# Head-mixing attention, layer norm and slot-routed expert feed-forward layer

A Trainium2 kernel in raw Bass, and a series of changes to it. Each change is traced through the code, then its result is given.

The kernel runs `B` = 4 batches on five engine programs: sync issues the DMAs, the tensor engine makes projections, scores and outputs in PSUM, and the scalar, vector and gpsimd engines share the elementwise work. Each batch first builds `Q`, `KH`, `KL` and `V` in `NC` = 4 chunks, then walks through attention tiles numbered T. For each tile the two halves of `psS` give a score bound in `nb`, an exponential in `pr` with sums, and a pair of half-precision parts for the next products. Normalisation and routing of earlier rows are interleaved with the tiles, and an expert feed-forward stage closes the batch. Counting semaphores alone order the engines; those listed in `FROM_ONE` start at 1, except `s_F`, which starts at `NC`.

## The inputs

The reference program's inputs, by name, type and shape:

~~~text
L0_attn_x: float32 [4, 2048, 256]
L0_attn_Wqkv: float32 [768, 256]
L0_attn_bqkv: float32 [768]
L0_attn_Wpre: float32 [16, 16]
L0_attn_Wpost: float32 [16, 16]
L0_attn_Wout: float32 [256, 256]
L0_attn_bout: float32 [256]
L0_ffn_ln_gamma: float32 [256]
L0_ffn_ln_beta: float32 [256]
L0_ffn_mu: float32 [256, 16, 16]
L0_ffn_scale: float32 [1]
L0_ffn_w1: float32 [16, 256, 64]
L0_ffn_b1: float32 [16, 64]
L0_ffn_w2: float32 [16, 64, 256]
L0_ffn_b2: float32 [16, 256]
~~~

## The kernel

This version passes the check below. Parts that the changes do not touch are left out, as marked.

~~~python
from contextlib import ExitStack
import math
import concourse.bass as bass
from concourse import mybir
import numpy as np
F32 = mybir.dt.float32
F32R = mybir.dt.float32r
F16 = mybir.dt.float16
I32 = mybir.dt.int32
ALU = mybir.AluOpType
ACT = mybir.ActivationFunctionType
X = mybir.AxisListType.X
P = 128
B, N, DIM = 4, 2048, 256
H, HD = 16, 16
HALF = HD // 2
KT = DIM // P
QI = P // H
HQ = QI // 2
HP = P // 2
TI = 16
NIT = N // (TI * QI)
TG = 8
GI = TG * QI
JT = N // P
NC = 4
CW = N // NC
NP = NC // 2
KQ = 2 * KT
JC = JT // NC
JH = JT // 2
LC = 3
NL = LC * CW
N2 = N // 2
GQ = H // 4
E, S, HID = 16, 16, 64
ES = E * S
EP = E // 2
PSCALE = 1024.0
LIFT = 14
RLIFT = 24
MDROP = PSCALE * 2.0 ** -RLIFT
ASCALE, KSCALE = 256.0, 16.0
SSCALE = 1.0 / (ASCALE * KSCALE)
LN_EPS = 1e-5
NORM_EPS2 = 1e-24
MAGIC = 1597463007.0
LOW = -3.0e38
NEWTON = 3
FIRST = dict(bias=1, y=4, residual=10, root1=(11, 4))
LATER = dict(norm=2, root2=(3, 4), turn_u=5, logits=6, keep=10, weigh=10, combine=10, turn_c=11)
LATER_END = dict(norm=2, root2=(3, 2), turn_u=6, logits=7, keep=8, weigh=8, combine=8, turn_c=9)
WHOLE = dict(bias=1, y=4, residual=5, root1=(6, 2), norm=11, root2=(12, 2), turn_u=13, logits=14, keep=15,
             weigh=15, combine=15, turn_c=15)
def in_work(it):
    if it == NIT:
        return []
    if it == NIT - 1:
        return [(it - 2, LATER_END), (it - 1, WHOLE)]
    return [(r, at) for r, at in ((it - 2, LATER), (it - 1, FIRST)) if r >= 0]
def seq_layer(nc, x, xT, wqk, wv, bqk, bv, wpre, wpost, imask, wout, bout, gamma, beta, mu, scale,
              w1, b1, w2, b2, cos_t, sin_t, ident_d, out):
    ctx = ExitStack()
    with ctx:
        def sb(name, shape, dt=F32):
            return ctx.enter_context(nc.sbuf_tensor(name, shape, dt))
        def sem(name):
            return ctx.enter_context(nc.semaphore(name))
        d_x1 = nc.dram_tensor("d_x1", (B, NIT, P, DIM), F32).ap()
        d_xn = nc.dram_tensor("d_xn", (B, NIT, P, DIM), F32).ap()
        d_lg = nc.dram_tensor("d_lg", (B, NIT, P, ES), F32).ap()
        d_ct = nc.dram_tensor("d_ct", (B, NIT, P, KT, P), F32).ap()
        big = sb("big", [P, JT * H * GI])
        PT = big[:, :].bitcast(F16).rearrange("p (j g s i) -> p j g s i", j=JT, g=H, s=2)
        KH = sb("KH", [P, KQ, NP, CW], F16)
        KL = sb("KL", [P, KQ, NP, CW], F16)
        V = sb("V", [P, JT, H, 2, HD], F16)
        Q = sb("Q", [P, KT, N])
        AX = sb("AX", [P, TG, KQ, 2, P], F16)
# ... lines 80 to 94 left out
        gamma_s = sb("gamma_s", [P, DIM])
        beta_s = sb("beta_s", [P, DIM])
        scale_s = sb("scale_s", [P, 1])
        mu_s = sb("mu_s", [P, KT, ES])
        ident = sb("ident", [P, P])
        ones = sb("ones", [P, P])
        top = sb("top", [P, 2, 2])
        nb = sb("nb", [P, 2, 2])
        sums = sb("sums", [P, 2, 2])
        nm = sb("nm", [P, 2])
        ff = sb("ff", [P, 2, 2])
        ws = sb("ws", [P, 2, 2])
        rc = sb("rc", [P, 2])
# ... lines 108 to 138 left out
        def part(n):
            nonlocal o
            v = big[:, o:o + n]
            o += n
            return v
# ... lines 144 to 155 left out
        XN = part(JT * (DIM + 1)).rearrange("p (r d) -> p r d", r=JT)
        LG = pr[:, :, :].rearrange("p a n -> p (a n)").rearrange("p (r e) -> p r e", r=JT)
        CT = part(JT * ES).rearrange("p (r e) -> p r e", r=JT)
        MB = part(ES)
# ... lines 160 to 162 left out
        SO = part(KT * DIM).rearrange("p (k d) -> p k d", k=KT)
        HB = part(EP * S).rearrange("p (a s) -> p a s", a=EP)
# ... lines 165 to 172 left out
        psS = ctx.enter_context(nc.psum_tensor("psS", [P, NC, CW], F32))
        psP = ctx.enter_context(nc.psum_tensor("psP", [P, 2, CW], F32))
        psO = ctx.enter_context(nc.psum_tensor("psO", [P, CW], F32))
        psM = ctx.enter_context(nc.psum_tensor("psM", [P, CW], F32))
# ... lines 177 to 191 left out
        s_rq = sem("s_rq")
        s_er = sem("s_er")
        s_kp = sem("s_kp")
        s_A = sem("s_A")
        s_ax = [sem(f"s_ax{k}") for k in range(TG)]
        s_S = sem("s_S")
        s_mx = sem("s_mx")
        s_exp = sem("s_exp")
        s_nb = sem("s_nb")
        s_nm = sem("s_nm")
        s_ws = sem("s_ws")
        s_f = sem("s_f")
        s_tot = sem("s_tot")
# ... lines 205 to 237 left out
        s_ld = sem("s_ld")
        s_ldc = sem("s_ldc")
        s_mp = sem("s_mp")
        s_md = sem("s_md")
        s_ma = sem("s_ma")
        s_out = sem("s_out")
        FROM_ONE = [s_A, s_nb, s_nm, s_ws, s_f, s_tot, s_rec, s_r0, s_rp, s_rh, s_rl, s_pl, s_plg, s_D, s_F, s_y, s_mx, s_exp, s_ph,
                    s_mh, s_ml, s_oc, s_CTc, s_t1, s_xb, s_st, s_nw, s_out, s_er]
        block = ctx.enter_context(nc.Block())
        wpost_2 = wpost.rearrange("(p two) g -> p two g", two=2)[:, 0, :]
        imask_2 = imask.rearrange("(p two) i -> p two i", two=2)[:, 0, :]
        CONSTS = [(wpre_s[:, :], wpre), (wpost_s[0:HP, :], wpost_2), (wpost_s[HP:P, :], wpost_2),
                  (imask_s[0:HP, :], imask_2), (imask_s[HP:P, :], imask_2), (bqk_s[:, 0:4], bqk),
                  (bqk_s[0:HP, 4:6], bqk[HP:P, 2:4]), (bqk_s[HP:P, 4:6], bqk[0:HP, 2:4]),
                  (bv_s[:, :], bv), (wout_s[:, :, :], wout), (bout_s[:, :], bout),
                  (gamma_s[:, :], gamma), (beta_s[:, :], beta), (scale_s[:, :], scale),
                  (mu_s[:, :, :], mu), (ident[:, :], ident_d)]
        def apart(e):
            e.sem_inc(s_carry, 1)
        def barrier(e, k):
            e.drain().then_inc(s_gone, 1)
            e.wait_ge(s_gone, 5 * k)
            apart(e)
        LEAD = TG - 1
        NW_DMA = 8 * 16
        NW = 8 * NEWTON + 1
        MP_MAXT, MP_MB, MP_SLOTS = 1, 2, 3
        MP_SIT, MP_H, MP_SO = 4, 5, 6
        MP = 6 + JT
        MD_CM, MD_DG = 1, 2
        MD_MB = 3
        MD_SUB = 4
        MD_REC, MD_SI, MD_SIT, MD_HB, MD_HZ, MD_SO = 9, 10, 11, 12, 13, 14
        MD_ROW = MD_SO
        MD_OUT = MD_ROW + 2 * JT + 1 + 3 + 4 * NEWTON
        MD = MD_OUT + 4
        MA = 6
        @block.sync
        def _(sp):
            for dst, src in CONSTS:
                sp.dma_start(dst, src).then_inc(s_const, 16)
            def tables():
                sp.dma_start(wqk_s, wqk).then_inc(s_w, 16)
                sp.dma_start(wv_s, wv).then_inc(s_w, 16)
                sp.dma_start(cos_s, cos_t).then_inc(s_w, 16)
                sp.dma_start(sin_s, sin_t).then_inc(s_w, 16)
                for half in range(2):
                    rows = slice(half * HP, (half + 1) * HP)
                    for dst, src in ((cosk, cos_t), (sink, sin_t)):
                        by_pair = src[rows, :].rearrange("p (c two n) -> p c two n", c=NP, two=2)
                        sp.dma_start(dst[rows, :, :], by_pair[:, :, half, :]).then_inc(s_w, 16)
            def keys_load(b, c):
                sp.dma_start(xT_s[c % 2], xT[b][:, :, c * CW:(c + 1) * CW]).then_inc(s_xT[c % 2], 16)
# ... lines 291 to 294 left out
            for b in range(B):
# ... lines 296 to 299 left out
                def row_load(r):
                    R = b * NIT + r
                    sp.wait_ge(s_xb, R + 1)
                    sp.dma_start(xr[:, :], x[b][r]).then_inc(s_xr, 16)
                def store_normed(r):
                    R = b * NIT + r
                    sp.wait_ge(s_x1, R + 1)
                    sp.dma_start(d_x1[b][r], x1[:, :]).then_inc(s_st, 16)
                    sp.wait_ge(s_xn, R + 1)
                    sp.dma_start(d_xn[b][r], xn[:, :]).then_inc(s_st, 16)
                def store_routed(r):
                    R = b * NIT + r
                    sp.wait_ge(s_Lc, R + 1)
                    sp.dma_start(d_lg[b][r], lg[:, :]).then_inc(s_st, 16)
                    sp.wait_ge(s_CTc, R + 1 + 1)
                    sp.dma_start(d_ct[b][r], cT[:, :, :]).then_inc(s_st, 16)
                def exchange(it, t):
                    T = (b * NIT + it) * TI + t
                    k8 = t % TG
                    sp.wait_ge(s_A, T * 4 + 4 + 1)
                    for half in range(2):
                        mine, other = slice(half * HP, (half + 1) * HP), slice((1 - half) * HP, (2 - half) * HP)
                        sp.dma_start(AX[mine, k8, KT:KQ, :, :], AX[other, k8, 0:KT, :, :]).then_inc(s_ax[k8], 16)
# ... lines 323 to 338 left out
                last = NIT - 1
                sp.wait_ge(s_A, tiles * 4 + 1)
                sp.dma_start(w1_s, w1).then_inc(s_ld, 16)
                sp.dma_start(w2_s, w2).then_inc(s_ld, 16)
                sp.wait_ge(s_st, (b + 1) * (64 * NIT) - 64 + 1)
                sp.wait_ge(s_pl, tiles * 2 + 1)
                sp.wait_ge(s_plg, tiles + 1)
                sp.dma_start(LG[:, 0:last, :], d_lg[b][0:last].rearrange("r p e -> p r e")).then_inc(s_ld, 16)
                sp.wait_ge(s_F, (b + 1) * (2 * NIT * NC) + NC)
                sp.dma_start(XN[:, 0:last, 0:DIM], d_xn[b][0:last].rearrange("r p d -> p r d")).then_inc(s_ld, 16)
                sp.dma_start(b1_s, b1).then_inc(s_ld, 16)
# ... lines 350 to 352 left out
                R = b * NIT + last
                sp.wait_ge(s_x1, R + 1)
                sp.dma_start(X1[:, last, :], x1[:, :]).then_inc(s_st, 16)
                sp.wait_ge(s_xn, R + 1)
                sp.dma_start(XN[:, last, 0:DIM], xn[:, :]).then_inc(s_st, 16)
                sp.wait_ge(s_Lc, R + 1)
                sp.dma_start(LG[:, last, :], lg[:, :]).then_inc(s_st, 16)
                sp.wait_ge(s_CTc, R + 1 + 1)
                sp.dma_start(CT[:, last, :], cT[:, :, :].rearrange("p k n -> p (k n)")).then_inc(s_st, 16)
                sp.wait_ge(s_S, tiles * 2)
                tables()
                if b + 1 < B:
                    for c in range(2):
                        keys_load(b + 1, c)
                for q in range(4):
                    sp.wait_ge(s_md, b * MD + MD_OUT + q + 1)
                    sp.dma_start(out[b][4 * q:4 * q + 4].rearrange("r p d -> p r d"),
                                 X1[:, 4 * q:4 * q + 4, :]).then_inc(s_out, 16)
            sp.wait_ge(s_out, B * 64 + 1)
            sp.wait_ge(s_w, (B + 1) * NW_DMA)
        @block.gpsimd
        def _(g):
            for s_ in FROM_ONE:
                g.sem_inc(s_, 1)
            g.sem_inc(s_F, NC - 1)
            g.memset(ones[:, :], 1.0).then_inc(s_setup, 1)
            barrier(g, 1)
            with g.Fori(0, B) as b:
                for c in range(NC):
                    n = slice(c * CW, (c + 1) * CW)
                    g.wait_ge(s_w, b * NW_DMA + NW_DMA)
                    g.wait_ge(s_raw, b * (2 * NC) + 2 * c + 2)
                    q0, q1 = raw[c % 2][:, 0, :], raw[c % 2][:, 1, :]
                    base = b * (6 * NC) + 6 * c
                    if c >= 1:
                        g.wait_ge(s_rq, base)
                    g.tensor_tensor(tc, q0, cos_s[:, n], ALU.mult).then_inc(s_rq, 1)
# ... lines 390 to 395 left out
                    g.wait_ge(s_rq, base + 5)
                    g.tensor_tensor(Q[:, 1, n], tc, td, ALU.add).then_inc(s_rq, 1)
                g.wait_ge(s_rq, b * (6 * NC) + 6 * NC)
                g.wait_ge(s_kp, (b + 1) * (4 * NC))
                apart(g)
                def mixq(it, t, fresh):
                    T = (b * NIT + it) * TI + t
                    if not fresh:
                        g.wait_ge(s_S, T * 2 - (TG - 1) * 2)
                    g.wait_ge(s_A, T * 4 + 1)
                    for h in range(2):
                        i0 = it * (TI * QI) + (t * QI + h * HQ)
                        v = at[:, :, h * HP:(h + 1) * HP].rearrange("p k (g i) -> p k g i", g=H)
                        apart(g)
                        g.tensor_tensor(v, Q[:, :, bass.ds(i0, HQ)].unsqueeze(2).broadcast_to([P, KT, H, HQ]),
                                        wpre_q[:, :].unsqueeze(1).unsqueeze(3).broadcast_to([P, KT, H, HQ]),
                                        ALU.mult).then_inc(s_A, 1)
                def mixq_high(it, t):
                    T = (b * NIT + it) * TI + t
                    g.wait_ge(s_A, T * 4 + 2 + 1)
                    apart(g)
                    g.tensor_copy(AX[:, t % TG, 0:KT, 0, :], at[:, :, :]).then_inc(s_A, 1)
                def mixq_low(it, t):
                    T = (b * NIT + it) * TI + t
                    g.wait_ge(s_A, T * 4 + 3 + 1)
                    g.tensor_tensor(AX[:, t % TG, 0:KT, 1, :], at[:, :, :], AX[:, t % TG, 0:KT, 0, :],
                                    ALU.subtract).then_inc(s_A, 1)
                def add_bias(r):
                    R = b * NIT + r
                    g.wait_ge(s_xr, R * 16 + 16)
                    g.wait_ge(s_t1, R + 1)
                    g.tensor_tensor(xb[:, :], xr[:, :], bout_s[:, :], ALU.add).then_inc(s_xb, 1)
                def newton(r, n0, n1, v, y, z, last):
                    R = b * NIT + r
                    for n in range(n0, n1):
# ... lines 431 to 438 left out
                        elif m == 2:
                            apart(g)
                            g.tensor_scalar(z, z, -0.5, 1.5, ALU.mult, ALU.add).then_inc(s_nw, 1)
                        else:
                            g.tensor_tensor(y, y, z, ALU.mult).then_inc(s_nw, 1)
                def root1(r, n0, n1):
                    if n0 == 0 < n1:
                        g.wait_ge(s_seed, b * NIT + r + 1)
                    newton(r, n0, n1, vr[:, :], yr[:, :], zr[:, :], -1)
                def root2(r, n0, n1):
                    if n0 == 0 < n1:
                        g.wait_ge(s_sq, b * NIT + r + 1)
                    newton(r, 4 * NEWTON + n0, 4 * NEWTON + n1, vq[:, :], yq[:, :], zq[:, :], NW - 1)
# ... lines 452 to 466 left out
                def low(T, t, early):
                    g.wait_ge(s_ph, T * 2 + 2 + 1)
                    if not early:
                        g.wait_ge(s_D, (T - 1) * 2 + 1)
                    g.tensor_tensor(pl[:, t % 2, NL:N], pr[:, t % 2, NL:N], ph[:, t % 2, NL:N],
                                    ALU.subtract).then_inc(s_plg, 1)
                def lower_bound(T, t):
                    p = t % 2
                    g.wait_ge(s_nb, T * 2 + 2 + 1)
                    apart(g)
                    g.tensor_scalar(nm[:, p:p + 1], nb[:, p, 0:1], nb[:, p, 1:2], None, ALU.min).then_inc(s_nm, 1)
                def total(T, t):
                    p = t % 2
                    g.wait_ge(s_exp, T * 2 + 2 + 1)
                    g.wait_ge(s_f, T + 1 + 1)
                    g.tensor_tensor(ws[:, p, :], sums[:, p, :], ff[:, p, :], ALU.mult).then_inc(s_ws, 1)
                    g.wait_ge(s_ws, T + 1 + 1)
                    g.tensor_tensor(tot[:, p:p + 1], ws[:, p, 0:1], ws[:, p, 1:2], ALU.add).then_inc(s_tot, 1)
                def weights(T, t):
                    p = t % 2
                    g.wait_ge(s_rec, T + 1 + 1)
                    g.tensor_tensor(rr[:, p, :], ff[:, p, :], rc[:, p:p + 1].broadcast_to([P, 2]), ALU.mult)\
                     .then_inc(s_r0, 1)
                def post(T, t):
                    g.wait_ge(s_r0, T + 1 + 1)
                    g.wait_ge(s_rl, T + 1)
                    apart(g)
                    g.tensor_tensor(rp[:, :, :], rt[:, :].unsqueeze(1).broadcast_to([P, 2, HP]),
                                    rr[:, t % 2, :].unsqueeze(2).broadcast_to([P, 2, HP]), ALU.mult).then_inc(s_rp, 1)
                def post_high(T, t, early):
                    g.wait_ge(s_rp, T + 1 + 1)
                    if not early:
                        g.wait_ge(s_D, (T - 3) * 2 + 1)
                    apart(g)
                    g.tensor_copy(rh[:, t % 4, :, :], rp[:, :, :]).then_inc(s_rh, 1)
                def post_low(T, t):
                    g.wait_ge(s_rh, T + 1 + 1)
                    g.tensor_tensor(rl[:, t % 4, :, :], rp[:, :, :], rh[:, t % 4, :, :],
                                    ALU.subtract).then_inc(s_rl, 1)
                def slot(it, t, first, live=True):
                    T = (b * NIT + it) * TI + t
# ... lines 508 to 548 left out
        def _(a):
            barrier(a, 1)
            with a.Fori(0, B) as b:
                for c in range(NC):
                    if c >= 2:
                        a.wait_ge(s_rq, b * (6 * NC) + 6 * (c - 1))
                    for f in range(2):
                        a.wait_ge(s_q, b * (2 * NC) + 2 * c + f + 1)
                        a.activation(raw[c % 2][:, f, :], psS[:, f, :], ACT.Identity,
                                     bias=bqk_s[:, f:f + 1]).then_inc(s_raw, 1)
                    if c == 0:
                        a.wait_ge(s_out, b * 64 + 1)
                    for h in range(2):
                        n_v = b * (2 * NC) + 2 * c + h
                        a.wait_ge(s_vc, n_v + 1)
                        a.activation(V[:, JC * c + 2 * h:JC * c + 2 * h + 2, :, 0, :], vb[h], ACT.Copy).then_inc(s_vh, 1)
                    for k, kr in enumerate((kr0, kr1)):
                        a.wait_ge(s_rk, b * (4 * NC) + 4 * c + 1 + k)
                        a.activation(KH[:, c % 2 * KT + k, c // 2, :], kr, ACT.Copy,
                                     scale=KSCALE).then_inc(s_kh, 1)
                def bound(T, t, h):
                    p = t % 2
                    a.wait_ge(s_mx, T * 2 + h + 1 + 1)
                    a.activation(nb[:, p, h:h + 1], top[:, p, h:h + 1], ACT.Copy, bias=LIFT * math.log(2.0),
                                 scale=-SSCALE).then_inc(s_nb, 1)
                def exps(T, t, h, early):
                    p = t % 2
                    a.wait_ge(s_nb, T * 2 + h + 1 + 1)
                    if not early:
                        a.wait_ge(s_pl, (T - 2) * 2 + h + 1 + 1)
                        if h == 0:
                            a.wait_ge(s_tot, T - 2 + 1 + 1)
                        else:
                            a.wait_ge(s_plg, T - 2 + 1 + 1)
                    a.activation(pr[:, p, h * N2:(h + 1) * N2], psS[:, 2 * h:2 * h + 2, :].rearrange("p c n -> p (c n)"),
                                 ACT.Exp, bias=nb[:, p, h:h + 1], scale=SSCALE,
                                 accum_out=sums[:, p, h:h + 1]).then_inc(s_exp, 1)
                def factor(T, t, early):
                    p = t % 2
                    a.wait_ge(s_nm, T + 1 + 1)
                    if not early:
                        a.wait_ge(s_r0, T - 2 + 1 + 1)
                    a.activation(ff[:, p, :], nb[:, p, :], ACT.Exp, bias=nm[:, p:p + 1], scale=-1.0).then_inc(s_f, 1)
                def mixed_high(T, t, c, Gd):
                    hf, ih = c // 2, c % 2
                    a.wait_ge(s_D, T * 2 + hf + 1 + 1)
                    if t % TG == 0:
                        a.wait_ge(s_F, Gd * NC + 2 * hf + 2)
                    i0 = (t % TG) * QI + ih * HQ
                    a.activation(PT[:, hf * JH:(hf + 1) * JH, :, 0, i0:i0 + HQ],
                                 psP[:, ih, :].rearrange("p (j g i) -> p j g i", j=JH, g=H),
                                 ACT.Copy, scale=MDROP).then_inc(s_mh, 1)
                def highs(T, t, h, early):
                    cs = slice(h * N2, (h + 1) * N2)
                    a.wait_ge(s_exp, T * 2 + h + 1 + 1)
                    if not early:
                        a.wait_ge(s_D, (T - 2) * 2 + h + 1 + 1)
                    a.activation(ph[:, t % 2, cs], pr[:, t % 2, cs], ACT.Copy).then_inc(s_ph, 1)
                def turn(r):
                    R = b * NIT + r
                    a.wait_ge(s_xuT, R + 1)
                    a.activation(xuT[:, :, :], psM[:, 0:DIM].rearrange("p (k n) -> p k n", k=KT),
                                 ACT.Copy).then_inc(s_xuTc, 1)
                def weigh(r):
                    R = b * NIT + r
                    a.wait_ge(s_nrm, R + 1)
                    a.activation(ew[:, :], lg[:, :], ACT.Exp, bias=nrm[:, 0:1], scale=1.0,
                                 accum_out=es_[:, 0:1]).then_inc(s_E, 1)
                def store_c(r):
                    R = b * NIT + r
                    a.wait_ge(s_CT, R + 1)
                    a.activation(cT[:, :, :], psM[:, 0:ES].rearrange("p (k n) -> p k n", k=KT),
                                 ACT.Copy).then_inc(s_CTc, 1)
                def slot(it, t, first, live=True):
                    T = (b * NIT + it) * TI + t
                    G = (b * NIT + it) * 2
                    early = first and t < 2
                    def mixed(c):
                        if not (first and t < 2):
                            mixed_high(T - 2, (t - 2) % TI, c, G + (t - 2) // TG)
                    mixed(0)
                    mixed(1)
                    if live:
                        bound(T, t, 0)
                        exps(T, t, 0, early)
                        highs(T, t, 0, early)
                    for r, at in in_work(it):
                        if t == at.get("weigh"):
                            weigh(r)
                    mixed(2)
                    mixed(3)
                    if live:
                        bound(T, t, 1)
                        exps(T, t, 1, early)
                        highs(T, t, 1, early)
                        factor(T, t, early)
                    for r, at in in_work(it):
                        if t == at.get("turn_u"):
                            turn(r)
# ... lines 648 to 664 left out
                    a.activation(HDg[rows, :, e2 * S:(e2 + 1) * S], HB[rows, :, :], ACT.Gelu)\
                        .then_inc(s_ma, 1)
                a.wait_ge(s_md, b * MD + MD_OUT)
        @block.vector
        def _(v):
            v.wait_ge(s_const, 16 * len(CONSTS))
            v.tensor_scalar(wout_s[:, :, :], wout_s[:, :, :], 1.0 / PSCALE, None, ALU.mult).then_inc(s_setup, 1)
            v.wait_ge(s_setup, 2)
            v.tensor_scalar(wpre_q[:, :], wpre_s[:, :], ASCALE * float(HD) ** -0.5, None, ALU.mult).then_inc(s_setup, 1)
            v.tensor_tensor(rt[:, :].rearrange("p (g i) -> p g i", g=H),
                            wpost_s[:, :].unsqueeze(2).broadcast_to([P, H, HQ]),
                            imask_s[:, 0:QI:2].unsqueeze(1).broadcast_to([P, H, HQ]), ALU.mult).then_inc(s_setup, 1)
            v.wait_ge(s_setup, 4)
            v.tensor_scalar(rt[:, :], rt[:, :], 2.0 ** RLIFT, None, ALU.mult).then_inc(s_setup, 1)
# ... lines 679 to 684 left out
            v.wait_ge(s_setup, 8)
            v.tensor_scalar(mv_, psM[:, 0:ES], NORM_EPS2, None, ALU.max).then_inc(s_setup, 1)
            n = 9
            def link(ins):
                nonlocal n
                ins.then_inc(s_setup, 1)
                n += 1
                v.wait_ge(s_setup, n)
# ... lines 693 to 702 left out
            with v.Fori(0, B) as b:
                v.memset(colmax[:, :], LOW).then_inc(s_dv, 1)
                for c in range(NC):
                    v.wait_ge(s_w, b * NW_DMA + NW_DMA)
                    base = b * (4 * NC) + 4 * c
                    part, pair = c % 2, c // 2
                    b0, b1_ = bqk_s[:, 2 + 2 * part:3 + 2 * part], bqk_s[:, 3 + 2 * part:4 + 2 * part]
                    def rope():
                        for f, (q0, q1), bias in ((0, (kc0, ks0), b0), (1, (ks1, kc1), b1_)):
                            v.wait_ge(s_k, b * (2 * NC) + 2 * c + f + 1)
                            for dst, tab in (((q0, cosk), (q1, sink)), ((q0, sink), (q1, cosk)))[f]:
                                v.scalar_tensor_tensor(out=dst, in0=psS[:, 2 + f, :], scalar=bias, in1=tab[:, pair, :],
                                                       op0=ALU.add, op1=ALU.mult).then_inc(s_kp, 1)
                        v.wait_ge(s_kp, base + 4)
                        v.tensor_tensor(kr0, kc0, ks1, ALU.subtract).then_inc(s_rk, 1)
                        v.tensor_tensor(kr1, ks0, kc1, ALU.add).then_inc(s_rk, 1)
                    def v_bias():
                        for h in range(2):
                            n_v = b * (2 * NC) + 2 * c + h
                            v.wait_ge(s_v, n_v + 1)
                            if c >= 1:
                                v.wait_ge(s_vl, n_v - 1)
                            v.tensor_tensor(vb[h].rearrange("p j g d -> p j (g d)"),
                                            psP[:, h, :].rearrange("p (j d) -> p j d", j=2),
                                            bv_s[:, :].unsqueeze(1).broadcast_to([P, 2, DIM]),
                                            ALU.add).then_inc(s_vc, 1)
                    for work in ((v_bias, rope), (rope, v_bias))[part]:
                        work()
# ... lines 731 to 735 left out
                    for h in range(2):
                        n_v = b * (2 * NC) + 2 * c + h
                        vh, vl = (V[:, JC * c + 2 * h:JC * c + 2 * h + 2, :, s_, :] for s_ in range(2))
                        v.wait_ge(s_vh, n_v + 1)
                        v.tensor_tensor(vl, vb[h], vh, ALU.subtract).then_inc(s_vl, 1)
                def half_max(T, t, h):
                    v.wait_ge(s_S, T * 2 + h + 1)
                    v.tensor_reduce(top[:, t % 2, h:h + 1], psS[:, 2 * h:2 * h + 2, :].rearrange("p c n -> p (c n)"),
                                    X, ALU.max).then_inc(s_mx, 1)
                def mixed_low(T, t, c):
                    v.wait_ge(s_mh, T * NC + c + 1 + 1)
                    hf, ih = c // 2, c % 2
                    i0 = (t % TG) * QI + ih * HQ
                    js = slice(hf * JH, (hf + 1) * JH)
                    v.scalar_tensor_tensor(out=PT[:, js, :, 1, i0:i0 + HQ],
                                           in0=psP[:, ih, :].rearrange("p (j g i) -> p j g i", j=JH, g=H),
                                           scalar=MDROP, in1=PT[:, js, :, 0, i0:i0 + HQ],
                                           op0=ALU.mult, op1=ALU.subtract).then_inc(s_ml, 1)
                def out_copy(Gd, half, R, part):
                    if part == 0:
                        v.wait_ge(s_F, (Gd + 1) * NC + NC)
                        v.wait_ge(s_y, R + 1)
                    qs = slice(part * GQ // 2, (part + 1) * GQ // 2)
                    ins = v.tensor_reduce(ot[:, qs, half * GI:(half + 1) * GI],
                                          psO[:, qs.start * P:qs.stop * P].rearrange("p (q s i) -> p q i s", s=2, i=GI),
                                          X, ALU.add)
                    ins.then_inc(s_oc, 1)
                def recip(T, t):
                    p = t % 2
                    v.wait_ge(s_tot, T + 1 + 1)
                    v.reciprocal(rc[:, p:p + 1], tot[:, p:p + 1]).then_inc(s_rec, 1)
                def low(T, t, h, early):
                    cs = (slice(0, N2), slice(N2, NL))[h]
                    v.wait_ge(s_ph, T * 2 + h + 1 + 1)
                    if not early:
                        v.wait_ge(s_D, (T - 2) * 2 + h + 1 + 1)
                    v.tensor_tensor(pl[:, t % 2, cs], pr[:, t % 2, cs], ph[:, t % 2, cs], ALU.subtract)\
                        .then_inc(s_pl, 1)
                STEPS = ("stats", "aggr", "var1", "var2", "half1", "centre", "norm2", "squares", "var3", "half2")
                DV = len(STEPS)
                def done(ins):
                    ins.then_inc(s_dv, 1)
                def after(R, step):
                    v.wait_ge(s_dv, R * DV + STEPS.index(step) + 1 + b + 1)
                def residual(r):
                    R = b * NIT + r
                    v.wait_ge(s_y, R + 1 + 1)
                    v.wait_ge(s_xb, R + 1 + 1)
                    v.tensor_tensor(t1[:, :], psM[:, DIM:2 * DIM], xb[:, :], ALU.add).then_inc(s_t1, 1)
                def stats(r):
                    R = b * NIT + r
                    v.wait_ge(s_t1, R + 1 + 1)
                    done(v.bn_stats(st[:, :], t1[:, :]))
                def aggr(r):
                    R = b * NIT + r
                    after(R, "stats")
                    apart(v)
                    done(v.bn_aggr(mv[:, :], st[:, :]))
                def variances(r):
                    R = b * NIT + r
                    after(R, "aggr")
                    done(v.tensor_scalar(vr[:, 0:1], mv[:, 1:2], LN_EPS, None, ALU.add))
                    done(v.tensor_scalar(vr[:, 1:2], mv[:, 1:2], 1.0 + LN_EPS, LN_EPS * LN_EPS,
                                         ALU.mult, ALU.add))
                def halve1(r):
                    R = b * NIT + r
                    after(R, "var2")
                    done(v.tensor_scalar(ir[:, :], vr[:, :].bitcast(I32), 1, None, ALU.logical_shift_right))
                def seed1(r):
                    R = b * NIT + r
                    after(R, "half1")
                    v.tensor_scalar(yr[:, :].bitcast(I32), ir[:, :], -1.0, MAGIC, ALU.mult, ALU.add).then_inc(s_seed, 1)
                def centre(r):
                    done(v.scalar_tensor_tensor(out=t2[:, :], in0=t1[:, :], scalar=mv[:, 0:1], in1=gamma_s[:, :],
                                                op0=ALU.subtract, op1=ALU.mult))
                def norm1(r):
                    R = b * NIT + r
                    v.wait_ge(s_nw, R * NW + 4 * NEWTON + 1)
                    v.wait_ge(s_st, R * 64 + 1)
                    v.tensor_scalar(x1[:, :], t1[:, :], mv[:, 0:1], yr[:, 0:1],
                                    ALU.subtract, ALU.mult).then_inc(s_x1, 1)
                def norm2(r):
                    R = b * NIT + r
                    after(R, "centre")
                    v.scalar_tensor_tensor(out=xn[:, :], in0=t2[:, :], scalar=yr[:, 1:2], in1=beta_s[:, :],
                                           op0=ALU.mult, op1=ALU.add).then_inc(s_xn, 1)
                    v.sem_inc(s_dv, 1)
                def squares(r):
                    R = b * NIT + r
                    v.wait_ge(s_xn, R + 1)
                    done(v.tensor_tensor_reduce(out=t2[:, :], in0=xn[:, :], in1=xn[:, :], scale=1.0,
                                                scalar=0.0, op0=ALU.mult, op1=ALU.add,
                                                accum_out=tt[:, 0:1]))
                def bound(r):
                    R = b * NIT + r
                    after(R, "squares")
                    done(v.tensor_scalar(vq[:, :], tt[:, 0:1], NORM_EPS2, None, ALU.max))
                def halve2(r):
                    R = b * NIT + r
                    after(R, "var3")
                    done(v.tensor_scalar(iq[:, :], vq[:, :].bitcast(I32), 1, None, ALU.logical_shift_right))
                def seed2(r):
                    R = b * NIT + r
                    after(R, "half2")
                    v.tensor_scalar(yq[:, :].bitcast(I32), iq[:, :], -1.0, MAGIC, ALU.mult, ALU.add).then_inc(s_sq, 1)
                def keep(r):
                    R = b * NIT + r
                    v.wait_ge(s_L, R + 1)
                    v.wait_ge(s_nw, R * NW + NW + 1)
                    v.tensor_scalar(lg[:, :], psM[:, 0:ES], zq[:, 0:1], None, ALU.mult).then_inc(s_Lc, 1)
                def row_max(r):
                    R = b * NIT + r
                    v.wait_ge(s_Lc, R + 1)
                    v.tensor_reduce(nrm[:, 0:1], lg[:, :], X, ALU.max, negate=True).then_inc(s_nrm, 1)
                def column(r):
                    v.tensor_tensor(colmax[:, :], colmax[:, :], lg[:, :], ALU.max).then_inc(s_er, 1)
                def esum(r):
                    R = b * NIT + r
                    v.wait_ge(s_E, R + 1)
                    v.reciprocal(er[:, 0:1], es_[:, 0:1]).then_inc(s_er, 1)
                def combine(r):
                    R = b * NIT + r
                    v.wait_ge(s_er, R * 2 + 2 + 1)
                    v.tensor_scalar(ew[:, :], ew[:, :], er[:, 0:1], None, ALU.mult).then_inc(s_C, 1)
                def copied(it, t, first, part):
                    if t % TG == 3 and not (first and t < TG) and it < NIT:
                        out_copy((b * NIT + it) * 2 + t // TG - 1, (t // TG + 1) % 2, b * NIT + it - (1 if t < TG else 0),
                                 part)
# ... lines 864 to 898 left out
                def slot(it, t, first, live=True):
                    T = (b * NIT + it) * TI + t
# ... lines 901 to 979 left out
                def step(ins):
                    nonlocal n
                    ins.then_inc(s_md, 1)
                    n += 1
                    v.wait_ge(s_md, m0 + n)
# ... lines 985 to 999 left out
        def _(pe):
# ... lines 1001 to 1005 left out
            with pe.Fori(0, B) as b:
# ... lines 1007 to 1021 left out
                def queries(c):
                    xc = xT_s[c % 2]
                    pe.wait_ge(s_xT[c % 2], b * (8 * NC) + 16 * (c // 2) + 16)
                    for f in range(2):
                        if c >= 1:
                            pe.wait_ge(s_raw, b * (2 * NC) + 2 * (c - 1) + f + 1)
                        for k in range(KT):
                            mm = pe.matmul(psS[:, f, :], wqk_s[:, k, f * P:(f + 1) * P], xc[:, k, :],
                                           start=k == 0, stop=k == KT - 1)
                        mm.then_inc(s_q, 1)
                def values(c):
                    xc = xT_s[c % 2]
                    for h in range(2):
                        if c >= 1:
                            pe.wait_ge(s_vc, b * (2 * NC) + 2 * (c - 1) + h + 1)
                        for j in range(2):
                            for k in range(KT):
                                j0 = (2 * h + j) * P
                                mm = pe.matmul(psP[:, h, j * DIM:(j + 1) * DIM], xc[:, k, j0:j0 + P],
                                               wv_s[:, k, :], start=k == 0, stop=k == KT - 1)
                        mm.then_inc(s_v, 1)
# ... lines 1043 to 1094 left out
                def y(r):
                    R = b * NIT + r
                    pe.wait_ge(s_oc, R * 4 + 4 + 1)
                    pe.wait_ge(s_t1, R + 1)
                    for q in range(GQ):
                        mm = pe.matmul(psM[:, DIM:2 * DIM], ot[:, q, :], wout_s[:, q, :], start=q == 0, stop=q == GQ - 1)
                    mm.then_inc(s_y, 1)
                def turn_u(r):
                    R = b * NIT + r
                    pe.wait_ge(s_xn, R + 1)
                    pe.wait_ge(s_CTc, R + 1)
                    for k in range(KT):
                        mm = pe.transpose(psM[:, k * P:(k + 1) * P], xn[:, k * P:(k + 1) * P], ident[:, :])
                    mm.then_inc(s_xuT, 1)
                def logits(r):
                    R = b * NIT + r
                    pe.wait_ge(s_xuTc, R + 1)
                    for k in range(KT):
                        mm = pe.matmul(psM[:, 0:ES], xuT[:, k, :], mu_s[:, k, :], start=k == 0, stop=k == KT - 1)
                    mm.then_inc(s_L, 1)
                def turn_c(r):
                    R = b * NIT + r
                    pe.wait_ge(s_C, R + 1)
                    for k in range(KT):
                        mm = pe.transpose(psM[:, k * P:(k + 1) * P], ew[:, k * P:(k + 1) * P], ident[:, :])
                    mm.then_inc(s_CT, 1)
                def slot(it, t, first, live=True):
                    T = (b * NIT + it) * TI + t
# ... lines 1123 to 1125 left out
                    def pieces(*which):
                        if t % TG == 2 and not (first and t < TG):
                            output(T - 2, (b * NIT + it) * 2 + t // TG - 1, which)
# ... lines 1129 to 1206 left out
def _tables():
    inv = (1.0 / np.float32(10000.0) ** (np.arange(0, HD, 2, dtype=np.float32) / np.float32(HD))).astype(np.float32)
    freqs = np.arange(N, dtype=np.float32)[:, None] * inv[None, :]
    both = []
    for f in (np.cos, np.sin):
        t = f(freqs.astype(np.float64)).astype(np.float32).T
        both.append(np.ascontiguousarray(np.tile(t, (H, 1))))
    return both
def kernel(**inputs):
# ... lines 1216 to 1220 left out
    rows = np.concatenate([order, order + HALF, DIM + order, DIM + order + HALF])
    def halves(m):
        return m.reshape(KT, P, -1).transpose(1, 0, 2)
    def wide(v):
        return np.broadcast_to(v.reshape(1, -1), (P, v.size))
    cos_t, sin_t = _tables()
    wo = np.tile(a["attn_Wout"].T.reshape(GQ, 4, 1, HD, DIM).transpose(1, 2, 3, 0, 4), (1, 2, 1, 1, 1))
    wo = wo.reshape(P, GQ, DIM)
    arrays = dict(
        x=a["attn_x"].reshape(B, NIT, P, DIM),
        xT=a["attn_x"].transpose(0, 2, 1).reshape(B, KT, P, N).transpose(0, 2, 1, 3),
        wqk=halves(wq[rows].T), wv=halves(wq[2 * DIM:].T),
        bqk=a["attn_bqkv"][rows].reshape(4, P).T, bv=wide(a["attn_bqkv"][2 * DIM:]),
        wpre=np.repeat(a["attn_Wpre"].T, HALF, axis=0), wpost=np.repeat(a["attn_Wpost"].T, QI, axis=0),
        imask=np.tile(np.eye(QI, dtype=np.float32), (H, 1)),
        wout=wo, bout=wide(a["attn_bout"]), gamma=wide(a["ffn_ln_gamma"]), beta=wide(a["ffn_ln_beta"]),
        mu=halves(a["ffn_mu"].reshape(DIM, ES)), scale=wide(a["ffn_scale"]),
        w1=a["ffn_w1"].transpose(1, 0, 2).reshape(KT, P, E, HID).transpose(1, 0, 2, 3),
        b1=a["ffn_b1"].reshape(EP, P).T, w2=a["ffn_w2"].reshape(EP, P, DIM).transpose(1, 0, 2),
# ... lines 1240 to 1244 left out
    args = {k: nc.dram_tensor("in_" + k, v.shape, F32, kind="ExternalInput").ap() for k, v in arrays.items()}
    out = nc.dram_tensor("out_0", (B, NIT, P, DIM), F32, kind="ExternalOutput").ap()
# ... lines 1247 to 1250 left out
~~~

## The check

Each version is built for the chip and then run in the instruction-level simulator with its race detector on. The run must end, and the outputs must be finite and agree with the reference within bounds. A version can fail by a data race (a PSUM bank conflict among them), a semaphore race, a deadlock, NaN or inf, wrong values, a read of memory that it has not written, or a refusal by the build. The simulator fills memory that was never written with NaN and refuses most reads of bytes that still belong to an earlier tile.

## Change 1, to the kernel above

~~~diff
--- before.py
+++ after.py
@@ -98,7 +98,8 @@
         mu_s = sb("mu_s", [P, KT, ES])
         ident = sb("ident", [P, P])
         ones = sb("ones", [P, P])
-        top = sb("top", [P, 2, 2])
+        lift = sb("lift", [P, 1])
+        spare = sb("spare", [P, N2], F16)
         nb = sb("nb", [P, 2, 2])
         sums = sb("sums", [P, 2, 2])
         nm = sb("nm", [P, 2])
@@ -195,7 +196,6 @@
         s_A = sem("s_A")
         s_ax = [sem(f"s_ax{k}") for k in range(TG)]
         s_S = sem("s_S")
-        s_mx = sem("s_mx")
         s_exp = sem("s_exp")
         s_nb = sem("s_nb")
         s_nm = sem("s_nm")
@@ -241,7 +241,7 @@
         s_md = sem("s_md")
         s_ma = sem("s_ma")
         s_out = sem("s_out")
-        FROM_ONE = [s_A, s_nb, s_nm, s_ws, s_f, s_tot, s_rec, s_r0, s_rp, s_rh, s_rl, s_pl, s_plg, s_D, s_F, s_y, s_mx, s_exp, s_ph,
+        FROM_ONE = [s_A, s_nb, s_nm, s_ws, s_f, s_tot, s_rec, s_r0, s_rp, s_rh, s_rl, s_pl, s_plg, s_D, s_F, s_y, s_exp, s_ph,
                     s_mh, s_ml, s_oc, s_CTc, s_t1, s_xb, s_st, s_nw, s_out, s_er]
         block = ctx.enter_context(nc.Block())
         wpost_2 = wpost.rearrange("(p two) g -> p two g", two=2)[:, 0, :]
@@ -566,11 +566,6 @@
                         a.wait_ge(s_rk, b * (4 * NC) + 4 * c + 1 + k)
                         a.activation(KH[:, c % 2 * KT + k, c // 2, :], kr, ACT.Copy,
                                      scale=KSCALE).then_inc(s_kh, 1)
-                def bound(T, t, h):
-                    p = t % 2
-                    a.wait_ge(s_mx, T * 2 + h + 1 + 1)
-                    a.activation(nb[:, p, h:h + 1], top[:, p, h:h + 1], ACT.Copy, bias=LIFT * math.log(2.0),
-                                 scale=-SSCALE).then_inc(s_nb, 1)
                 def exps(T, t, h, early):
                     p = t % 2
                     a.wait_ge(s_nb, T * 2 + h + 1 + 1)
@@ -629,7 +624,6 @@
                     mixed(0)
                     mixed(1)
                     if live:
-                        bound(T, t, 0)
                         exps(T, t, 0, early)
                         highs(T, t, 0, early)
                     for r, at in in_work(it):
@@ -638,7 +632,6 @@
                     mixed(2)
                     mixed(3)
                     if live:
-                        bound(T, t, 1)
                         exps(T, t, 1, early)
                         highs(T, t, 1, early)
                         factor(T, t, early)
@@ -668,6 +661,7 @@
         @block.vector
         def _(v):
             v.wait_ge(s_const, 16 * len(CONSTS))
+            v.memset(lift[:, :], -LIFT * math.log(2.0) / SSCALE)
             v.tensor_scalar(wout_s[:, :, :], wout_s[:, :, :], 1.0 / PSCALE, None, ALU.mult).then_inc(s_setup, 1)
             v.wait_ge(s_setup, 2)
             v.tensor_scalar(wpre_q[:, :], wpre_s[:, :], ASCALE * float(HD) ** -0.5, None, ALU.mult).then_inc(s_setup, 1)
@@ -740,8 +734,12 @@
                         v.tensor_tensor(vl, vb[h], vh, ALU.subtract).then_inc(s_vl, 1)
                 def half_max(T, t, h):
                     v.wait_ge(s_S, T * 2 + h + 1)
-                    v.tensor_reduce(top[:, t % 2, h:h + 1], psS[:, 2 * h:2 * h + 2, :].rearrange("p c n -> p (c n)"),
-                                    X, ALU.max).then_inc(s_mx, 1)
+                    v.wait_ge(s_nb, T * 2 + h + 1)
+                    apart(v)
+                    v.tensor_tensor_reduce(out=spare[:, :], in0=psS[:, 2 * h:2 * h + 2, :].rearrange("p c n -> p (c n)"),
+                                           in1=lift[:, 0:1].broadcast_to([P, N2]), scale=-SSCALE, scalar=-LOW,
+                                           op0=ALU.add, op1=ALU.min,
+                                           accum_out=nb[:, t % 2, h:h + 1]).then_inc(s_nb, 1)
                 def mixed_low(T, t, c):
                     v.wait_ge(s_mh, T * NC + c + 1 + 1)
                     hf, ih = c // 2, c % 2
~~~

The change replaces the `tensor_reduce` into `top` and the scalar-engine `bound` with one vector `tensor_tensor_reduce` that writes `nb` directly, using `lift` and a scratch output `spare`. Two things are to be checked: whether each `nb` slot is rewritten only after its readers two tiles earlier have finished, and whether the minimum taken with `lift` and `-SSCALE` equals the bound that `exps` expects.

`nb` is indexed by `t % 2`, so tile T rewrites the slot of tile T - 2. That slot is read by `exps` and `factor` on the scalar engine and by `lower_bound` on gpsimd. `factor` waits `s_nm, T + 1 + 1`, hence follows `lower_bound`, and the scalar `slot` issues `factor(T - 2)` before `exps(T - 1)` in a strict FIFO queue. `half_max` waits on `s_S`. `psS` holds one tile, so those scores overwrite the banks that `exps(T - 1, h)` reads, an order the kernel above already needs and the diff leaves alone. Every reader is done by then.

`s_nb` starts at 1 and gains two per tile, so the wait for `T * 2 + h + 1` covers every earlier half and orders `spare`.

`lift` holds -14·ln 2·4096 and `SSCALE` is 1/4096. The reduction adds `lift`, multiplies by `-SSCALE` and takes the minimum from a seed of 3.0e38: 14·ln 2 - max/4096, up to rounding what `ACT.Copy` made of `top`. The `lift` memset precedes the `wout_s` scaling that `v.wait_ge(s_setup, 2)` awaits.

Verdict: it passes the check.

Result: the version passed the check.

## Change 2, to the kernel above

~~~diff
--- before.py
+++ after.py
@@ -247,8 +247,7 @@
         wpost_2 = wpost.rearrange("(p two) g -> p two g", two=2)[:, 0, :]
         imask_2 = imask.rearrange("(p two) i -> p two i", two=2)[:, 0, :]
         CONSTS = [(wpre_s[:, :], wpre), (wpost_s[0:HP, :], wpost_2), (wpost_s[HP:P, :], wpost_2),
-                  (imask_s[0:HP, :], imask_2), (imask_s[HP:P, :], imask_2), (bqk_s[:, 0:4], bqk),
-                  (bqk_s[0:HP, 4:6], bqk[HP:P, 2:4]), (bqk_s[HP:P, 4:6], bqk[0:HP, 2:4]),
+                  (imask_s[0:HP, :], imask_2), (imask_s[HP:P, :], imask_2), (bqk_s[:, :], bqk),
                   (bv_s[:, :], bv), (wout_s[:, :, :], wout), (bout_s[:, :], bout),
                   (gamma_s[:, :], gamma), (beta_s[:, :], beta), (scale_s[:, :], scale),
                   (mu_s[:, :, :], mu), (ident[:, :], ident_d)]
@@ -1224,13 +1223,15 @@
     def wide(v):
         return np.broadcast_to(v.reshape(1, -1), (P, v.size))
     cos_t, sin_t = _tables()
+    bqk = a["attn_bqkv"][rows].reshape(4, P).T
+    bqk = np.concatenate([bqk, np.roll(bqk[:, 2:], HP, axis=0)], axis=1)
     wo = np.tile(a["attn_Wout"].T.reshape(GQ, 4, 1, HD, DIM).transpose(1, 2, 3, 0, 4), (1, 2, 1, 1, 1))
     wo = wo.reshape(P, GQ, DIM)
     arrays = dict(
         x=a["attn_x"].reshape(B, NIT, P, DIM),
         xT=a["attn_x"].transpose(0, 2, 1).reshape(B, KT, P, N).transpose(0, 2, 1, 3),
         wqk=halves(wq[rows].T), wv=halves(wq[2 * DIM:].T),
-        bqk=a["attn_bqkv"][rows].reshape(4, P).T, bv=wide(a["attn_bqkv"][2 * DIM:]),
+        bqk=bqk, bv=wide(a["attn_bqkv"][2 * DIM:]),
         wpre=np.repeat(a["attn_Wpre"].T, HALF, axis=0), wpost=np.repeat(a["attn_Wpost"].T, QI, axis=0),
         imask=np.tile(np.eye(QI, dtype=np.float32), (H, 1)),
         wout=wo, bout=wide(a["attn_bout"]), gamma=wide(a["ffn_ln_gamma"]), beta=wide(a["ffn_ln_beta"]),
~~~

The change builds the six-column `bqk` array on the host and loads `bqk_s` with one DMA in place of three. Two things are to be checked: whether `np.roll` by `HP` puts the same values into columns 4 and 5 as the two half-swapped loads did, and whether every wait on `s_const` matches the shorter `CONSTS` list.

The two dropped loads wrote `bqk_s[0:HP, 4:6]` from rows 64 to 127 of columns 2 and 3, and `bqk_s[HP:P, 4:6]` from rows 0 to 63. `np.roll(bqk[:, 2:], HP, axis=0)` moves row p to row (p + 64) mod 128, so rows 0 to 63 receive rows 64 to 127 and the other half receives rows 0 to 63. Concatenation along axis 1 puts these behind the original four columns. The input tensor takes its size from `v.shape`, so `in_bqk` becomes 128 by 6, and `rope` finds the same biases at columns 4 and 5 when `part` is 1.

`CONSTS` had 16 entries and now has 14. The sync loop `for dst, src in CONSTS` adds 16 for each, for a total of 224. The printed wait is `v.wait_ge(s_const, 16 * len(CONSTS))`, which is computed from the same list and also gives 224. That is the full sum of all loads, so it is reached only when every one has landed, the wider `bqk_s` load included.

Verdict: it passes the check.

Result: the version passed the check.

## Change 3, on top of change 1

~~~diff
--- before.py
+++ after.py
@@ -734,7 +734,6 @@
                         v.tensor_tensor(vl, vb[h], vh, ALU.subtract).then_inc(s_vl, 1)
                 def half_max(T, t, h):
                     v.wait_ge(s_S, T * 2 + h + 1)
-                    v.wait_ge(s_nb, T * 2 + h + 1)
                     apart(v)
                     v.tensor_tensor_reduce(out=spare[:, :], in0=psS[:, 2 * h:2 * h + 2, :].rearrange("p c n -> p (c n)"),
                                            in1=lift[:, 0:1].broadcast_to([P, N2]), scale=-SSCALE, scalar=-LOW,
~~~

The change removes the vector engine's wait on `s_nb` at the head of `half_max` and keeps `apart(v)`. Two things are to be checked: whether consecutive `tensor_tensor_reduce` writes to `spare` remain ordered, and whether a count on `s_nb` still tells `exps` and `lower_bound` that the particular `nb` half they read has been written.

`spare` is a single buffer of `N2` elements, and every `half_max` writes all of it, for half 0 and half 1 alike. What remains ahead of the write is `v.wait_ge(s_S, T * 2 + h + 1)` and `apart(v)`. For half 1 the `s_S` count reports scores in banks 2 and 3 of `psS`, written by the tensor engine to other banks than half 0 reads, so it says nothing about the vector engine's half 0 reduction. `apart` is `e.sem_inc(s_carry, 1)`, a bare increment on which this function does not wait.

No printed line puts another wait between the two calls, so at the first tile half 1 may write `spare` while half 0's write is not known to be complete; queue order alone is no completion signal. That is an unordered write over a write. No printed line reads `spare`, so a chip would lose no value by it, but the detector's rule is broken.

`s_nb` is unaffected: it starts at 1, each reduction still adds 1 in FIFO order, and `exps` waits `T * 2 + h + 1 + 1`, `lower_bound` `T * 2 + 2 + 1`.

Verdict: it fails with a data race.

Result: the version failed with a data race.

~~~text
RaceCondition: Single-core race (core 0)
WRITE(spare) without proper synchronization with prior op WRITE(spare) which is DVE instruction #72, but this WRITE is only synchronized with DVE instructions through #71.
Prior Instruction I-29518 : DVE TENSOR_TENSOR_REDUCE_ADD_MIN out=[dt.float16@spare_set:[[1024, 128], [1, 1024]], dt.float32@nb_set:[[4, 128], [1, 1]]] in=[dt.float32@psS_set:[[2048, 128], [1, 1024]], dt.float32@lift_set:[[1, 128], [0, 1024]], 300000000000000000000000000000000000000, -0.000244140625] isa_opcode=174 verify=True op_name=TENSOR_TENSOR_REDUCE_ADD_MIN rd1_en=True subdim=0 shape=CustomDveShape.TTSS imm2=0.0 row=1 perf_max=0 stateful=False 
[cut]
~~~

## Change 4, on top of change 1

~~~diff
--- before.py
+++ after.py
@@ -734,8 +734,6 @@
                         v.tensor_tensor(vl, vb[h], vh, ALU.subtract).then_inc(s_vl, 1)
                 def half_max(T, t, h):
                     v.wait_ge(s_S, T * 2 + h + 1)
-                    v.wait_ge(s_nb, T * 2 + h + 1)
-                    apart(v)
                     v.tensor_tensor_reduce(out=spare[:, :], in0=psS[:, 2 * h:2 * h + 2, :].rearrange("p c n -> p (c n)"),
                                            in1=lift[:, 0:1].broadcast_to([P, N2]), scale=-SSCALE, scalar=-LOW,
                                            op0=ALU.add, op1=ALU.min,
~~~

The change removes both the wait on `s_nb` and the call `apart(v)` from `half_max`, leaving only the wait on `s_S` before the reduction. Two things are to be checked: whether `half_max` needs no separation from the vector instruction issued before it, and whether successive writes to `spare` and increments of `s_nb` stay in order.

`apart(v)` is `e.sem_inc(s_carry, 1)`, and no printed line waits on `s_carry`. The Trainium skill's page "PSUM — Partial Sum Buffer" says that an increment made by the sequencer itself does not report that earlier engine instructions have completed, so the call ordered no data. The reduction also reads one PSUM input, `psS`, and one SBUF input, `lift`, so it has no pair of SBUF inputs in different quadrants. Dropping `apart` by itself takes away no data ordering.

The line `v.wait_ge(s_nb, T * 2 + h + 1)` is another matter. `s_nb` starts at 1 and each reduction adds 1, so this wait held a half until all `T * 2 + h` earlier ones had finished. Now only `s_S` remains, and it counts the tensor engine's score halves. Half 0 of the first tile writes all of `spare`; half 1 needs only `s_S` at 2 and writes the same 1024 elements.

No printed wait orders the two writes to `spare`. The increments of `s_nb` still come in queue order, and nothing printed reads `spare`, so only the detector's rule is broken.

Verdict: it fails with a data race.

Result: the version failed with a data race.

~~~text
RaceCondition: Single-core race (core 0)
WRITE(spare) without proper synchronization with prior op WRITE(spare) which is DVE instruction #72, but this WRITE is only synchronized with DVE instructions through #71.
Prior Instruction I-29517 : DVE TENSOR_TENSOR_REDUCE_ADD_MIN wait:S[s_S]>=R[DVE_tmp_29514] out=[dt.float16@spare_set:[[1024, 128], [1, 1024]], dt.float32@nb_set:[[4, 128], [1, 1]]] in=[dt.float32@psS_set:[[2048, 128], [1, 1024]], dt.float32@lift_set:[[1, 128], [0, 1024]], 300000000000000000000000000000000000000, -0.000244140625] isa_opcode=174 verify=True op_name=TENSOR_TENSOR_REDUCE_ADD_MIN rd1_en=True subdim=0 shape=CustomDveShape.TTSS imm2=0.0 row=1 perf_max=0 stateful=False 
[cut]
~~~

## Change 5, on top of change 2

~~~diff
--- before.py
+++ after.py
@@ -719,8 +719,6 @@
                         for h in range(2):
                             n_v = b * (2 * NC) + 2 * c + h
                             v.wait_ge(s_v, n_v + 1)
-                            if c >= 1:
-                                v.wait_ge(s_vl, n_v - 1)
                             v.tensor_tensor(vb[h].rearrange("p j g d -> p j (g d)"),
                                             psP[:, h, :].rearrange("p (j d) -> p j d", j=2),
                                             bv_s[:, :].unsqueeze(1).broadcast_to([P, 2, DIM]),
~~~

The change removes the wait on `s_vl` that `v_bias` made, from the second chunk on, before rewriting `vb[h]`. Two things are to be checked: whether the subtraction into `vl` for the previous chunk has finished reading `vb[h]` before it is rewritten, and whether the scalar engine's copy of `vb[h]` into `V` has also finished by then.

For odd chunks the loop runs `rope` first, and its `v.wait_ge(s_kp, base + 4)` proves complete four vector instructions issued after the previous chunk's subtractions. So chunk 1 rewrites `vb[h]` safely. For even chunks `v_bias` runs first. Chunk 1 ends with the two subtractions that read `vb[0]` and `vb[1]` and add to `s_vl`. Chunk 2 then passes the `s_w` wait and reaches `v.wait_ge(s_v, n_v + 1)` with `n_v` = 4.

`s_v` at 5 comes from `values(2)`, which waits on `s_vc`, the count of bias additions, not of subtractions. No vector instruction runs between those subtractions and the rewrite, and the subtractions add only to `s_vl`. So `vb[0]` is rewritten with chunk 1's read of it not known to be finished.

The scalar copy is covered: each subtraction waits `s_vh, n_v + 1`, so the vector engine saw chunk 1's copies of `vb[h]` complete before it went on to chunk 2. The race is on the vector engine's own read.

Verdict: it fails with a data race.

Result: the version failed with a data race.

~~~text
RaceCondition: Single-core race (core 0)
WRITE(big) without proper synchronization with prior op READ(big) which is DVE instruction #45, but this WRITE is only synchronized with DVE instructions through #42.
Prior Instruction I-30467 : DVE TensorTensor wait:S[s_vh]>=R[DVE_tmp_30443] out=[dt.float16@V_set+2064:[[8192, 128], [32, 32], [1, 16]]] in=[dt.float32@big_set+6144:[[16384, 128], [1, 512]], dt.float16@V_set+2048:[[8192, 128], [32, 32], [1, 16]]] op=AluOpType.subtract  update:S[s_vl]++1
Current Instruction I-30474 : DVE TensorTensor wait:S[s_v]>=R[DVE_tmp_30471] out=[dt.float32@big_set+6144:[[16384, 128], [1, 512]]] in=[dt.float32@psP_set:[[1024, 128], [1, 512]], dt.float32@bv_s_set:[[256, 128], [0, 2], [1, 256]]] op=AluOpType.add  update:S[s_vc]++1
~~~

## Change 6, on top of change 1

~~~diff
--- before.py
+++ after.py
@@ -359,7 +359,6 @@
                 sp.dma_start(LG[:, last, :], lg[:, :]).then_inc(s_st, 16)
                 sp.wait_ge(s_CTc, R + 1 + 1)
                 sp.dma_start(CT[:, last, :], cT[:, :, :].rearrange("p k n -> p (k n)")).then_inc(s_st, 16)
-                sp.wait_ge(s_S, tiles * 2)
                 tables()
                 if b + 1 < B:
                     for c in range(2):
@@ -369,7 +368,7 @@
                     sp.dma_start(out[b][4 * q:4 * q + 4].rearrange("r p d -> p r d"),
                                  X1[:, 4 * q:4 * q + 4, :]).then_inc(s_out, 16)
             sp.wait_ge(s_out, B * 64 + 1)
-            sp.wait_ge(s_w, (B + 1) * NW_DMA)
+            sp.wait_ge(s_w, (B + 1) * 64)
         @block.gpsimd
         def _(g):
             for s_ in FROM_ONE:
@@ -380,7 +379,7 @@
             with g.Fori(0, B) as b:
                 for c in range(NC):
                     n = slice(c * CW, (c + 1) * CW)
-                    g.wait_ge(s_w, b * NW_DMA + NW_DMA)
+                    g.wait_ge(s_w, b * 64 + 64)
                     g.wait_ge(s_raw, b * (2 * NC) + 2 * c + 2)
                     q0, q1 = raw[c % 2][:, 0, :], raw[c % 2][:, 1, :]
                     base = b * (6 * NC) + 6 * c
~~~

The change drops the wait on `s_S` before the `tables()` reload and lowers the `s_w` thresholds of the gpsimd loop and the final sync wait to 64 per batch. Two things are to be checked: whether those `s_w` counts guarantee that the batch's `cos_s` and `sin_s` have landed, and whether all earlier users of the memory that `tables()` and `keys_load` overwrite have finished.

`tables()` issues eight DMAs on `s_w`, 16 each: `wqk_s`, `wv_s`, `cos_s`, `sin_s`, then four for `cosk` and `sink`. All eight are in flight together and end at 128. The Trainium skill's page "DMA: Bandwidth & Descriptors" says each DMA's 16 is made of separate engine completions, and that with several in flight on one semaphore a partial count does not tell which data landed. Gpsimd's first wait is for 64 of 128. The `cosk` and `sink` loads can supply part of that while `cos_s` or `sin_s` is still arriving, so the `s_w` wait is ambiguous in batch 0.

The removed `s_S` wait was implied: sync already waits `s_pl, tiles * 2 + 1`, and `low` follows `s_ph`, `s_exp`, `s_nb` and so `s_S` for every half.

In batch 1 gpsimd asks for 128, which the first eight loads already supply, so this wait does not cover the reload. Batch 0 meets the fault.

Verdict: it fails with a semaphore race.

Result: the version failed with a semaphore race.

~~~text
SemaphoreRace: Pool (I-95790) waits for semaphore $104 s_w >= 64, which can be met by SP (I-68) (incremented it to 16), SP (I-69) (incremented it to 32), SP (I-70) (incremented it to 48), SP (I-71) (incremented it to 64) and also by SP (I-72) (incremented it to 80), SP (I-73) (incremented it to 96), SP (I-74) (incremented it to 112), SP (I-75) (incremented it to 128): on hardware the wait may pass after either.
~~~
